# A change to a kernel

A Trainium2 kernel in raw Bass. Each change is traced through the code before it is run; then its result is given, and at the end why.

## The inputs

From the reference program:

~~~python
kernel_name = 'mk_seq_postln_d1_jaxref_r4_817bd3'
~~~

The reference program's inputs, by name, type and shape:

~~~text
L0_attn_x: float32 [4, 2048, 256]
L0_attn_in_proj_w: float32 [1024, 256]
L0_attn_in_proj_b: float32 [1024]
L0_attn_conv_w: float32 [512, 4]
L0_attn_conv_b: float32 [512]
L0_attn_A_log: float32 [16, 512]
L0_attn_D: float32 [512]
L0_attn_x_proj_w: float32 [96, 512]
L0_attn_dt_proj_w: float32 [512, 64]
L0_attn_dt_proj_b: float32 [512]
L0_attn_out_proj_w: float32 [256, 512]
L0_attn_out_proj_b: float32 [256]
L0_ffn_gate_w: float32 [256, 16]
L0_ffn_gate_b: float32 [16]
L0_ffn_shared_wg: float32 [256, 128]
L0_ffn_shared_wu: float32 [256, 128]
L0_ffn_shared_wd: float32 [128, 256]
L0_ffn_experts_wg: float32 [16, 256, 128]
L0_ffn_experts_wu: float32 [16, 256, 128]
L0_ffn_experts_wd: float32 [16, 128, 256]
~~~

## The kernel

This version passes the check below. Parts that the changes do not touch are left out, as marked.

~~~python
from contextlib import ExitStack
import concourse.bass as bass
from concourse import mybir
F32 = mybir.dt.float32
BF16 = mybir.dt.bfloat16
U32 = mybir.dt.uint32
ALU = mybir.AluOpType
ACT = mybir.ActivationFunctionType
P = 128
T = 512
NB, L, DM = 4, 2048, 256
NW = L // T
UNITS = NB * NW
DI = 512
CH = DI // P
KT = DM // P
# ... lines 17 to 20 left out
TT = T // P
EPS = 1e-5
NE = 16
# ... lines 24 to 34 left out
SLOTS = 4
# ... lines 36 to 38 left out
ND, NF = KINDS.count("d"), KINDS.count("f")
STATE = [KINDS[:j].count("d") if k == "d" else ND + KINDS[:j].count("f") for j, k in enumerate(KINDS)]
def count(unit, per, add):
    j, k = unit
    return per * k + add if isinstance(j, int) and j == 0 else j * (2 * per) + (per * k + add)
def number(unit):
    return count(unit, 1, 0)
# ... lines 46 to 48 left out
def later(unit, n=1):
    return (unit[0], unit[1] + n)
# ... lines 51 to 56 left out
def wait(eng, sem, value):
    if not isinstance(value, int) or value > 0:
        eng.wait_ge(sem, value)
ROWS = UNITS * T
# ... lines 61 to 67 stand in the diff
        def sb(name, shape, dt=F32):
            return self.stack.enter_context(nc.sbuf_tensor(name, shape, dt))
# ... lines 70 to 72 left out
        self.b_gate = self.dt_out[RANK:, DM + P:DM + P + NE]
        self.w_out = sb("w_out", [P, CH, DM])
        self.w_gate = sb("w_gate", [P, KT, NE])
# ... lines 76 to 82 stand in the diff
        self.spread = sb("spread", [P, TT])
        self.shift = self.stats[:, :, 0]
        self.score = sb("score", [P, TT, NE])
        self.top = sb("top", [P, TT, 8])
# ... lines 87 to 92 left out
        self.place_f = sb("place_f", [P, 2, TT])
# ... lines 94 to 101 stand in the diff
    return v.unsqueeze(1).to_broadcast([P, n, NE])
# ... lines 103 to 108 stand in the diff
            return ctx.enter_context(nc.sbuf_tensor(name, shape, dt))
        def psum(name, shape):
            return ctx.enter_context(nc.psum_tensor(name, shape, F32))
        def sem(name):
            return ctx.enter_context(nc.semaphore(name))
# ... lines 114 to 125 left out
        ident = kept.ident
# ... lines 127 to 131 left out
        steps = sb("steps_of", [P, P])
        b_steps = sb("b_steps", [P, NF, TT, P])
        bc_tok = sb("bc_tok", [P, TT, 2 * NS])
        x_rows = sb("x_conv_rows", [P, CH, TT, P])
# ... lines 136 to 145 left out
        x_tok = kept.x_tok
# ... lines 147 to 156 left out
        x1_t = y_gated[:, CH - KT:]
# ... lines 158 to 163 left out
        bias = hc[0:2 * 32 + 1, 0, 0, 0:DM]
        bias_rest = hc[0:2 * 32 + 1, 0, 0, DM:]
        y_ps = psum("y_ps", [P, 2, T])
# ... lines 167 to 178 left out
        ends_in = sem("ends_in")
# ... lines 180 to 188 stand in the diff
        shifts_ready = sem("shifts_ready")
# ... lines 190 to 224 left out
        norm_step = sem("norm_step")
# ... lines 226 to 248 left out
        NEXT = ["x0", "x1", "x2", "x3", "c0", "c1", "c2", "c3", "low", "bc", "d0", "d1", "T0", "T1", "z0", "z1"]
        OWN = ["d2", "d3", "T2", "T3", "r0", "r1", "r2", "r3", "z2", "z3"]
# ... lines 251 to 271 left out
            def has(self, tile):
                return tile in self.tiles
# ... lines 274 to 278 left out
        FIRST = len(NEXT)
# ... lines 280 to 282 left out
        second = Plan(NEXT + OWN, FIRST)
# ... lines 284 to 323 left out
        def whole(eng, unit_program):
# ... lines 325 to 328 left out
            unit_program((0, UNITS - 1), last)
        EARLY = ["w_in", "b_in"]
        SMALL = ["taps", "a_log", "b_conv", "b_dt"]
# ... lines 332 to 337 stand in the diff
        block = ctx.enter_context(nc.Block())
        @block.sync
        def _(sp):
# ... lines 341 to 373 left out
            def unit_program(u, plan):
                nq = (u[1] + 1) % 2
                for i in range(PAIRS):
# ... lines 377 to 383 left out
# ... lines 384 to 390 stand in the diff
                        emptied_all(sp, plan, u, ["t1"])
                        sp.dma_start(d["x1_t"][number(later(u, -1))], x1_t).then_inc(x1_t_out, 16)
# ... lines 393 to 408 left out
        def _(pool):
# ... lines 410 to 419 left out
            nc.gpsimd.affine_select(out=ident[:], in_=ident[:], compare_op=ALU.not_equal, fill=1.0, base=0,
                                    pattern=[[-1, P]], channel_multiplier=1).then_inc(ident_ready, 1)
            for n, (fill, base) in enumerate(((1.0, 0), (-1.0, 1))):
                wait(pool, steps_ready, n)
                nc.gpsimd.affine_select(out=steps[:], in_=steps[:], compare_op=ALU.not_equal, fill=fill, base=base,
                                        pattern=[[-1, P]], channel_multiplier=1).then_inc(steps_ready, 1)
# ... lines 426 to 429 left out
            nc.gpsimd.iota(kept.place[:], pattern=[[P, 2 * TT]], base=SPARE, channel_multiplier=1).then_inc(routing_made, 1)
# ... lines 431 to 436 stand in the diff
            IDS_AT, CANDIDATES_AT, PLACES_AT, PLACES_SEEN = 46, 53, 58, 61
            def find_candidates(u, plan):
                pool.wait_ge(x1_t_out, count(u, 16, 0))
                emptied_all(pool, plan, u, ["pf"])
                nc.gpsimd.tensor_tensor(kept.candidates.rearrange("p a t e -> p a (t e)"),
# ... lines 442 to 451 stand in the diff
# ... lines 452 to 464 left out
            def add_relu(n, c):
                pool.wait_ge(softplus_step, count(n, LOGS, log_step(c, FACTORS - 1)))
                nc.gpsimd.tensor_tensor(dt[:, c], dt[:, c], poly[:, c % 2], ALU.add).then_inc(dt_ready, 1)
# ... lines 468 to 473 stand in the diff
                        pool.wait_ge(route, count(later(u, -1), ROUTE, ROUTE))
                    pu, pi = before(u, i, 1)
                    if on_pool(pi) and not (plan is second and i == 0):
# ... lines 477 to 486 left out
                    if m in ADD_RELU_AT:
                        c = ADD_RELU_AT[m]
                        if c >= 2:
# ... lines 490 to 497 stand in the diff
# ... lines 498 to 504 left out
        def _(act):
# ... lines 506 to 554 left out
            def tile(u, plan, t):
# ... lines 556 to 599 left out
                elif kind == "d":
# ... lines 601 to 609 left out
                    nc.scalar.activation(dt[:, c], work[:, bank], ACT.Relu,
                                         bias=b_dt[:, c:c + 1]).then_inc(emptied[bank], 1)
# ... lines 612 to 614 left out
            def squared(n, g, k):
# ... lines 616 to 622 left out
                if k == 1:
# ... lines 624 to 634 stand in the diff
            def halo_in(n):
                nc.scalar.activation(x_in[:, :, 0:HALO], halo[:, batch(n)], ACT.Copy).then_inc(halo_moved, 1)
            def halo_out(u):
                nc.scalar.activation(halo[:, batch(later(u))], x_in[:, :, T:], ACT.Copy).then_inc(halo_moved, 1)
            def normalise(pu):
                shift = kept.shift
                act.wait_ge(norm_step, count(pu, NORM, NORM))
                for tt in range(TT):
                    one = nc.scalar.activation(shift[:, tt:tt + 1], mean_var[:, tt, 0:1], ACT.Copy, scale=spread[:, tt:tt + 1])
                one.then_inc(shifted, 1)
                act.wait_ge(shifted, count(pu, 2, 1))
                nc.scalar.activation(shift, shift, ACT.Copy, scale=-1.0).then_inc(shifted, 1)
                act.wait_ge(shifted, count(pu, 2, 2))
                for tt in range(TT):
                    nc.scalar.activation(x_tok[:, tt], x_tok[:, tt], ACT.Identity, scale=spread[:, tt:tt + 1],
                                         bias=kept.shift[:, tt:tt + 1]).then_inc(normed, 1)
# ... lines 651 to 661 left out
            def weave(u, plan, m):
# ... lines 663 to 676 left out
                if plan.has("c0") and m in (26, 42):
                    half = 0 if m == 26 else 2
# ... lines 679 to 686 stand in the diff
# ... lines 687 to 875 left out
        def _(dve):
# ... lines 877 to 999 left out
            def normalise(pu):
                dve.wait_ge(std_ready, count(pu, 1, 1))
                nc.vector.reciprocal(spread, spread).then_inc(norm_step, 1)
# ... lines 1003 to 1101 left out
            whole(dve, unit_program)
# ... lines 1103 to 1108 stand in the diff
LAST = UNITS - 1
# ... lines 1110 to 1122 left out
def moe(nc, d):
    kept = d["kept"]
    with kept.stack, ExitStack() as ctx:
        def sb(name, shape, dt=F32):
            return ctx.enter_context(nc.sbuf_tensor(name, shape, dt))
        def sem(name):
# ... lines 1129 to 1144 stand in the diff
        silu = sb("silu", [P, 2, T])
        hidden = sb("hidden", [P, 2, T])
        following = kept.following
# ... lines 1148 to 1154 left out
        past = sb("past", [NE, SLOT_TILES])
        owner_f = sb("owner_f", [1, SLOT_TILES])
# ... lines 1157 to 1177 stand in the diff
        turn_ps = banks[:, 2:4]
# ... lines 1179 to 1187 left out
        y_ps = banks[:, 5:7]
        g_ps, u_ps = banks[:, 0:2], banks[:, 2:4]
        d_ps = [banks[:, 4 + 2 * q:6 + 2 * q].rearrange("p a t -> p (a t)").rearrange("p (a f) -> p a f", a=TT) for q in range(2)]
        experts_in = sem("experts_in")
        x_last_in = sem("x_last_in")
        made = sem("moe_constants_made")
        out_made = sem("out_made")
        norm_step = sem("last_norm_step")
# ... lines 1196 to 1200 left out
        route = sem("last_route")
        counted = sem("counted")
# ... lines 1203 to 1208 stand in the diff
        ends_made = sem("ends_made")
# ... lines 1210 to 1216 stand in the diff
        e_silu_ready = sem("e_silu_ready")
        e_hidden_ready = sem("e_hidden_ready")
# ... lines 1219 to 1224 stand in the diff
        silu_ready = sem("silu_ready")
# ... lines 1226 to 1241 stand in the diff
            with eng.Fori(1, BODIES - 1) as r:
                for c in range(BODY):
# ... lines 1244 to 1246 left out
        def tile_no(r, c):
            return r * BODY + c
        block = ctx.enter_context(nc.Block())
        @block.sync
        def _(sp):
            sp.dma_start(x_tok[:], d["x_tok"][LAST]).then_inc(x_last_in, 16)
            sp.dma_start(w_up[:, 0:6], d["w_up"][:, 0:6]).then_inc(experts_in, 16)
            sp.dma_start(w_down[:], d["w_down"]).then_inc(experts_in, 16)
# ... lines 1255 to 1261 stand in the diff
            for reg in pad_regs:
                at = sp.snap(reg, min_val=0, max_val=SPARE - P)
                sp.dma_start(d["x_rows"][bass.ds(at, P)], zeros[:]).then_inc(padded, 16)
            sp.wait_ge(scattered_before, 16 * 2 * TT)
            sp.wait_ge(scattered, 16 * 2 * TT)
            sp.wait_ge(padded, 16 * NE)
            sp.wait_ge(spare_zeroed, 16)
            sp.wait_ge(step, OWNERS_AT)
            row_regs = [sp.alloc_register(f"row{c}") for c in range(2 * BODY)]
# ... lines 1271 to 1339 stand in the diff
            nc.scalar.activation(spread[:], spread[:], ACT.Sqrt).then_inc(std_ready, 1)
            act.wait_ge(turned, 1)
            nc.scalar.activation(x1_t[:, LAST, 0], turn_ps[:, 0], ACT.Copy).then_inc(x1_t_last, 1)
            act.wait_ge(logits_made, 1)
            score = kept.score[:].rearrange("p t e -> p (t e)")
# ... lines 1345 to 1350 stand in the diff
                    act.wait_ge(y_made, tile_no(r, c) - 1)
# ... lines 1352 to 1362 left out
            def gate(i):
                act.wait_ge(up_ready, i + 1)
# ... lines 1365 to 1378 stand in the diff
# ... lines 1379 to 1411 left out
            pe.wait_ge(step, 8)
            nc.tensor.matmul(owner_ps, lane_one[0:NE], past[:], start=True, stop=True)
            nc.tensor.matmul(row_ps, jump_of[:], past[:], start=True, stop=True).then_inc(owners_made, 1)
# ... lines 1415 to 1428 stand in the diff
                if k is None or k >= 2:
                    pe.wait_ge(e_hidden_ready, tile_no(r, c) - 1)
# ... lines 1431 to 1447 left out
            def body(r, k0):
                owners = load_owners(r)
                for c in range(BODY):
                    k = None if k0 is None else k0 + c
                    old = None if k0 is None else k - 2
                    if old is None or old >= 0:
                        turn_hidden(r, c - 2, old)
                    if k is None or k + 1 < SLOT_TILES:
                        if c + 1 < BODY:
                            turn_slots(r, c + 1, None if k is None else k + 1)
                        else:
                            turn_slots(r + 1, 0, None if k is None else k + 1)
                    up_slots(r, c, k, owners[c])
                    if old is None or old >= 0:
                        down_slots(r, c - 2, old, owners[c - 2])
                return owners
# ... lines 1464 to 1472 left out
            def up(i):
# ... lines 1474 to 1476 left out
                for o, at in ((g_ps, 0), (u_ps, IF)):
                    for k in range(KT):
                        one = nc.tensor.matmul(o[:, i % 2], w_up[:, SHARED, k, at:at + IF], x1_t[:, i, k], start=(k == 0), stop=(k == KT - 1))
# ... lines 1480 to 1491 stand in the diff
            for i in range(UNITS):
                if i + 1 < UNITS:
# ... lines 1494 to 1496 left out
        def _(dve):
            AX = mybir.AxisListType.X
# ... lines 1499 to 1518 left out
            for tt in range(TT):
                tok = x_tok[:, tt]
                V.tensor_scalar(tok, tok, mean_var[:, tt, 0:1], spread[:, tt:tt + 1], ALU.subtract, ALU.mult).then_inc(norm_step, 1)
            dve.wait_ge(turned, 2)
# ... lines 1523 to 1528 stand in the diff
            dve.wait_ge(route, 1)
# ... lines 1530 to 1543 left out
            V.tensor_copy(following, ahead_ps[:, TT * NE:]).then_inc(ahead_used, 1)
            dve.wait_ge(ahead_used, 2)
            V.tensor_reduce(kept.place_f[:], kept.candidates, AX, ALU.add).then_inc(route, 1)
# ... lines 1547 to 1556 stand in the diff
                done_steps[0] += 1
                dve.wait_ge(step, done_steps[0])
            dve.wait_ge(made, MADE)
# ... lines 1560 to 1574 left out
            done(V.tensor_copy(owner[:, BEHIND:], owner_f[:]))
            done(V.memset(owner[:, 0:BEHIND], 0))
# ... lines 1577 to 1601 stand in the diff
                    dve.wait_ge(e_up, tile_no(r, c) - 3)
                V.tensor_copy(xt[:, c % 4], xt_ps[:, c % 2, 0:DM]).then_inc(xt_ready, 1)
            def gate_hidden(r, c, k):
                dve.wait_ge(e_silu_ready, tile_no(r, c) + 1)
# ... lines 1606 to 1628 stand in the diff
# ... lines 1629 to 1631 left out
                V.tensor_tensor(hidden[:, i % 2], silu[:, i % 2], u_ps[:, i % 2], ALU.mult).then_inc(hidden_ready, 1)
            def mix(i):
# ... lines 1634 to 1671 stand in the diff
# ... lines 1672 to 1700 left out
    d["x_rows"] = nc.dram_tensor("x_rows", (SLOT_ROWS, DM), F32, kind="Internal").ap()
    d["y_rows"] = nc.dram_tensor("y_rows", (SLOT_TILES * P, DM), F32, kind="Internal").ap()
# ... lines 1703 to 1708 left out
~~~

## The check

Each version is built for the chip and then run in the instruction-level simulator with its race detector on. The run must end, and the outputs must be finite and agree with the reference within bounds. A version can fail by a data race, a semaphore race, a deadlock, NaN or inf, wrong values, a read of memory that it has not written, or a refusal by the build. The simulator fills memory that was never written with NaN and refuses most reads of bytes that still belong to an earlier tile.

## Change 1, to the kernel above

~~~diff
--- before.py
+++ after.py
@@ -61,7 +61,11 @@
 TILES = ROWS // P
 REGION = ROWS + P
 SPARE = NE * REGION
+PLANE = ROWS + P
+HOME, OTHER, SUM = DM, DM + 1, DM + 2
+ROW = DM + 3
 ROUTE = 8
+COLUMNS = 5
 class Kept:
     def __init__(self, nc):
         self.stack = ExitStack()
@@ -76,7 +80,9 @@
         self.ident = sb("ident", [P, P])
         self.tri = sb("tri", [P, P], BF16)
         self.full = sb("full", [P, P], BF16)
-        self.x_tok = sb("x_tok", [P, TT, DM])
+        self.rows = sb("x_tok", [P, TT, ROW])
+        self.x_tok = self.rows[:, :, 0:DM]
+        self.home_steps = sb("home_steps", [P, 2, TT])
         self.y_gated = sb("y_gated", [P, CH, T])
         self.stats = sb("stats", [P, TT, 6])
         self.mean_var = sb("mean_var", [P, TT, 2])
@@ -94,8 +100,6 @@
         self.place = sb("place", [P, 2, TT], U32)
         self.ahead = sb("ahead", [P, TT + 1, NE])
         self.following = self.ahead[:, TT]
-        self.best = sb("best", [P, 2, TILES])
-        self.slot_f = sb("slot_f", [P, 2, TILES])
 def over_experts(v, n):
     return v.unsqueeze(2).to_broadcast([P, n, NE])
 def over_tiles(v, n):
@@ -103,6 +107,8 @@
 def mamba(nc, d):
     d["kept"] = kept = Kept(nc)
     d["x1_t"] = nc.dram_tensor("x1_t_rows", (UNITS, P, KT, T), F32, kind="Internal").ap()
+    d["x_rows"] = nc.dram_tensor("slot_rows", (SLOT_ROWS, ROW), F32, kind="Internal").ap()
+    d["y_planes"] = nc.dram_tensor("y_planes", (2 * PLANE, DM), F32, kind="Internal").ap()
     bc_dram = nc.dram_tensor("bc_rows", (2, 2 * NS, T), F32, kind="Internal").ap()
     with ExitStack() as ctx:
         def sb(name, shape, dt=F32):
@@ -180,9 +186,9 @@
         x1_t_out = sem("x1_t_out")
         routing_made = sem("routing_made")
         score_ready = sem("score_ready")
-        noted = sem("noted")
         route = sem("route")
         scattered = sem("scattered")
+        columns = sem("columns")
         ident_ready = sem("ident_ready")
         steps_ready = sem("steps_ready")
         zeroed = sem("zeroed")
@@ -332,6 +338,8 @@
         LATER = ["w_dt", "w_out", "b_out", "w_gate", "b_gate"]
         holders = dict(w_in=w_in, w_dt=w_dt, w_out=w_out, b_out=b_out, w_gate=w_gate, b_gate=b_gate, b_in=b_in, taps=taps,
                        b_conv=b_conv, b_dt=b_dt, a_log=a_log)
+        SCATTER_AT = (1, 2, 3, 4, 8, 9, 10, 11)
+        FIRST_AT, SECOND_AT = SCATTER_AT[0] - 1, SCATTER_AT[TT] - 1
         ADD_RELU_AT = {9: 2, 13: 3, 58: 0, 62: 1}
         def log_step(c, k):
             return c // 2 * 2 * FACTORS + 2 * k + c % 2 + 1
@@ -384,7 +392,7 @@
                     nu, ni = after(u, i, 4)
                     if plain(ni) and not (plan is last and nu != u):
                         load_b(nu, ni)
-                    if i == 4 and plan is not second:
+                    if i == SCATTER_AT[-1] // 2 + 1 and plan is not second:
                         sp.wait_ge(scattered, count(u, 16 * 2 * TT, 0))
                         sp.dma_start(x_tok[:], d["x_tok"][number(later(u, -1))]).then_inc(x_tok_in, 16)
                     if i == 16 and plan is not second:
@@ -431,6 +439,11 @@
             pool.wait_ge(routing_made, 4)
             nc.gpsimd.affine_select(out=kept.tri[:], in_=kept.tri[:], compare_op=ALU.is_ge, fill=1.0, base=0,
                                     pattern=[[-1, P]], channel_multiplier=1).then_inc(routing_made, 1)
+            nc.gpsimd.memset(kept.home_steps[:, 0], float(T - PLANE)).then_inc(columns, 1)
+            nc.gpsimd.memset(kept.home_steps[:, 1], float(PLANE)).then_inc(columns, 1)
+            nc.gpsimd.memset(kept.top[:], 1.0).then_inc(columns, 1)
+            nc.gpsimd.iota(kept.rows[:, :, HOME], pattern=[[P, TT]], base=PLANE - 2 * T, channel_multiplier=1,
+                           allow_small_or_imprecise_dtypes=True).then_inc(columns, 1)
             for held, pattern in ((kept.experts[:], [[1, NE]]), (kept.following, [[REGION, NE]])):
                 nc.gpsimd.iota(held, pattern=pattern, base=0, channel_multiplier=0,
                                allow_small_or_imprecise_dtypes=True).then_inc(routing_made, 1)
@@ -442,10 +455,19 @@
                                         kept.chosen[:, :, 0:TT].rearrange("p a t e -> p a (t e)"),
                                         kept.ahead[:, 0:TT].rearrange("p t e -> p (t e)").unsqueeze(1).to_broadcast([P, 2, TT * NE]),
                                         ALU.mult).then_inc(route, 1)
-            def scatter(n):
-                tt, r = divmod(n, 2)
+            def first_columns(u):
+                wait(pool, columns, count(later(u, -1), COLUMNS, 4))
+                nc.gpsimd.tensor_tensor(kept.rows[:, :, HOME], kept.rows[:, :, HOME], kept.home_steps[:, 0], ALU.add).then_inc(columns, 1)
+                nc.gpsimd.tensor_copy(kept.rows[:, :, OTHER], kept.top[:, :, 1]).then_inc(columns, 1)
+                nc.gpsimd.tensor_tensor(kept.rows[:, :, SUM], kept.top[:, :, 0], kept.top[:, :, 1], ALU.add).then_inc(columns, 1)
+            def second_columns(u):
+                pool.wait_ge(scattered, count(later(u, -1), 16 * 2 * TT, 16 * TT))
+                nc.gpsimd.tensor_tensor(kept.rows[:, :, HOME], kept.rows[:, :, HOME], kept.home_steps[:, 1], ALU.add).then_inc(columns, 1)
+                nc.gpsimd.tensor_copy(kept.rows[:, :, OTHER], kept.top[:, :, 0]).then_inc(columns, 1)
+            def scatter(u, n):
+                r, tt = divmod(n, TT)
                 nc.gpsimd.indirect_dma_start(d["x_rows"], bass.IndirectOffsetOnAxis(kept.place[:, r, tt:tt + 1], 0),
-                                             x_tok[:, tt], None).then_inc(scattered, 16)
+                                             kept.rows[:, tt], None).then_inc(scattered, 16)
             def make_u(u, i, e):
                 n = plain_pairs(i)
                 if e == 0:
@@ -468,6 +490,10 @@
             def unit_program(u, plan):
                 for m in range(ITEMS):
                     i, e = divmod(m, 2)
+                    if plan is not second and m == SCATTER_AT[0]:
+                        pool.wait_ge(columns, count(later(u, -1), COLUMNS, 7))
+                    if plan is not second and m == SCATTER_AT[TT]:
+                        pool.wait_ge(columns, count(later(u, -1), COLUMNS, 9))
                     if plan is not second and m in (IDS_AT, PLACES_AT):
                         pool.wait_ge(route, count(later(u, -1), ROUTE, 2 if m == IDS_AT else 7))
                     if plan is not second and m == PLACES_SEEN:
@@ -490,8 +516,12 @@
                             add_relu(u, c)
                         elif plan is not last:
                             add_relu(later(u), c)
-                    if plan is not second and m < 2 * TT:
-                        scatter(m)
+                    if plan is not second and m == FIRST_AT:
+                        first_columns(u)
+                    if plan is not second and m == SECOND_AT:
+                        second_columns(u)
+                    if plan is not second and m in SCATTER_AT:
+                        scatter(u, SCATTER_AT.index(m))
             for c in range(2):
                 add_relu((0, 0), c)
             for i in range(2):
@@ -624,11 +654,6 @@
                     wait(act, dt_ready, count(n, CH, 2 * g))
                 root, _, _ = ATANH[k - 1]
                 nc.scalar.activation(out[:], square[:], ACT.Square, scale=root, bias=shifts[:, k:k + 1]).then_inc(square_ready, 1)
-            def note(u):
-                at = bass.ds(number(later(u, -1)) * TT, TT)
-                act.wait_ge(route, count(later(u, -1), ROUTE, ROUTE))
-                nc.scalar.activation(kept.slot_f[:, :, at], kept.place_f[:], ACT.Copy).then_inc(noted, 1)
-                nc.scalar.activation(kept.best[:, :, at], kept.top[:, :, 0:2].rearrange("p t r -> p r t"), ACT.Copy).then_inc(noted, 1)
             def root(pu):
                 act.wait_ge(norm_step, count(pu, NORM, 11))
                 nc.scalar.activation(spread, spread, ACT.Sqrt).then_inc(std_ready, 1)
@@ -679,8 +704,6 @@
                     emptied_all(act, plan, u, [f"c{c}" for c in (half, half + 1)])
                     two = x_conv[:, nq, half:half + 2]
                     nc.scalar.activation(two, two, ACT.Silu).then_inc(x_conv_ready, 1)
-                if m == 61 and plan.has("pf"):
-                    note(u)
                 if m == 19 and plan.has("o0"):
                     root(later(u, -1))
                 if plan.has("d2"):
@@ -1103,6 +1126,8 @@
             for c in (CH - 2, CH - 1):
                 make_gated((0, UNITS - 1), c)
 GROUP = 4
+BODY = 2 * GROUP
+PAIR = 2
 SLOT_TILES = 2 * TILES + NE
 SLOT_ROWS = SPARE + NE * P
 SHARED = NE
@@ -1129,16 +1154,15 @@
             return ctx.enter_context(nc.semaphore(name))
         w_up = sb("w_up", [P, NE + 1, KT, 2 * IF])
         w_down = sb("w_down", [P, NE + 1, DM])
-        ident, best, slot_f = kept.ident, kept.best, kept.slot_f
+        ident = kept.ident
         y_gated = kept.y_gated
-        x_tok = sb("x_last", [P, TT, DM])
+        last_rows = sb("x_last", [P, 2, TT, ROW])
+        x_tok = last_rows[:, 0, :, 0:DM]
         stats, mean_var, spread = kept.stats, kept.mean_var, kept.spread
-        twice = sb("twice", [P, P])
-        zeros = sb("zeros", [P, DM])
+        zeros = sb("zeros", [P, ROW])
         steps = sb("steps", [P, TILES])
         tile_seq = sb("tile_seq", [P, SLOT_TILES])
         region_of = sb("region_of", [P, 1])
-        region = sb("region", [P, NE])
         lane_one = sb("lane_one", [P, 1])
         x1_t = sb("x1_t", [P, UNITS, KT, T])
         mixed_rows = sb("mixed_rows", [P, 4, TT, DM])
@@ -1157,21 +1181,19 @@
         row_f = sb("row_f", [1, SLOT_TILES])
         owner = sb("owner", [1, BEHIND + SLOT_TILES], U32)
         row = sb("row", [1, SLOT_TILES + 2 * GROUP], U32)
-        jump = sb("jump", [P, NE])
-        used = sb("used", [P, NE])
-        table = sb("table", [P, TILES, NE])
-        lost = sb("lost", [P, TILES])
-        result = sb("result", [P, 2, TILES], U32)
+        home = sb("home", [P, BODY], U32)
+        weight = sb("weight", [P, BODY])
         moe_mean_var = sb("moe_mean_var", [P, 2, TT, 2])
         moe_stats = sb("moe_stats", [P, 2, TT, 6])
         moe_spread = sb("moe_spread", [P, 2, TT])
+        moe_shift = sb("moe_shift", [P, 2, TT])
         NG = 4
-        gathered = sb("gathered", [P, NG, TT, 2, DM])
-        room = gathered[:].rearrange("p n t r f -> p n (t r f)")
-        x_slots = room[:, 0].rearrange("p (g c f) -> p g c f", g=2, c=GROUP)
-        y_slots = room[:, 1].rearrange("p (g c f) -> p g c f", g=2, c=GROUP)
-        xt = room[:, 2, 0:4 * DM].rearrange("p (a f) -> p a f", a=4)
-        small = room[:, 3].rearrange("p (a f) -> p a f", a=16)
+        gathered = sb("gathered", [P, NG, 2, TT, DM])
+        room = gathered[:].rearrange("p n r t f -> p (n r t f)")
+        y_slots = room[:, 0:BODY * DM].rearrange("p (c f) -> p c f", c=BODY)
+        xt = room[:, BODY * DM:(BODY + 4) * DM].rearrange("p (a f) -> p a f", a=4)
+        small = room[:, (BODY + 4) * DM:(BODY + 8) * DM].rearrange("p (a f) -> p a f", a=8)
+        x_slots = room[:, (BODY + 8) * DM:(BODY + 8) * DM + BODY * ROW].rearrange("p (c f) -> p c f", c=BODY)
         e_silu, e_hidden, e_hidden_t = small[:, 0:2], small[:, 2:4], small[:, 4:6]
         banks = ctx.enter_context(nc.psum_tensor("banks", [P, 8, T], F32))
         o_ps = banks[:, 0:2].rearrange("p a t -> p (a t)").rearrange("p (a f) -> p a f", a=TT)
@@ -1203,6 +1225,8 @@
         ahead_used = sem("ahead_used")
         scattered = sem("last_scattered")
         scattered_before = sem("scattered_before")
+        columns = sem("last_columns")
+        copied = sem("x_last_copied")
         spare_zeroed = sem("spare_zeroed")
         padded = sem("padded")
         following_turned = sem("following_turned")
@@ -1210,7 +1234,7 @@
         owners_made = sem("owners_made")
         step = sem("table_step")
         x1_t_in = [sem(f"x1_t_in{q}") for q in range(4)]
-        x_slots_in = [sem(f"x_slots_in{q}") for q in range(2)]
+        x_slots_in = [sem(f"x_slots_in{q}") for q in range(BODY // PAIR)]
         xt_made = sem("xt_made")
         xt_ready = sem("xt_ready")
         e_up = sem("e_up")
@@ -1219,6 +1243,7 @@
         ht_made = sem("ht_made")
         ht_ready = sem("ht_ready")
         y_made = sem("y_made")
+        homes_ready = sem("homes_ready")
         y_ready = sem("y_ready")
         y_stored = [sem(f"y_stored{q}") for q in range(2)]
         up_ready = sem("up_ready")
@@ -1226,16 +1251,17 @@
         hidden_ready = sem("hidden_ready")
         down_ready = sem("down_ready")
         gathered_in = [sem(f"gathered_in{q}") for q in range(NG)]
+        planes_added = sem("planes_added")
         mixed = sem("mixed")
         norm = sem("moe_norm_step")
         std = sem("moe_std_ready")
+        out_ready = sem("out_ready")
         out_stored = [sem(f"out_stored{q}") for q in range(4)]
-        MOE_NORM = 2 * TT + 3 + TT
+        MOE_NORM = 2 * TT + 3
         MADE = 8
         LAST_NORM = 3 + 2 * TT + 2 + TT
-        BODY = 2 * GROUP
         BODIES = SLOT_TILES // BODY
-        PADS_AT, OWNERS_AT, RESULTS_AT = 1, 13, 27
+        PADS_AT, OWNERS_AT = 1, 13
         def tiles(eng, program):
             for c in range(BODY):
                 program(0, c, c)
@@ -1255,7 +1281,7 @@
             sp.dma_start(w_up[:, 6:], d["w_up"][:, 6:]).then_inc(experts_in, 16)
             sp.wait_ge(made, MADE)
             sp.dma_start(d["x_rows"][SPARE:].rearrange("(s p) f -> p s f", p=P),
-                         zeros[:].unsqueeze(1).to_broadcast([P, NE, DM])).then_inc(spare_zeroed, 16)
+                         zeros[:].unsqueeze(1).to_broadcast([P, NE, ROW])).then_inc(spare_zeroed, 16)
             sp.wait_ge(step, PADS_AT)
             pad_regs = [sp.alloc_register(f"pad{e}") for e in range(NE)]
             sp.load(pad_regs, pad[0:1, 0:NE])
@@ -1271,69 +1297,89 @@
             def rows_of(r):
                 sp.load(row_regs, row[0:1, bass.ds(r * BODY, 2 * BODY)])
                 return [sp.snap(reg, min_val=0, max_val=SLOT_ROWS - P) for reg in row_regs]
-            def load(rows, g):
-                for c in range(GROUP):
-                    sp.dma_start(x_slots[:, g, c], d["x_rows"][bass.ds(rows[g * GROUP + c], P)]).then_inc(x_slots_in[g], 16)
-            def store(r, g):
-                sp.wait_ge(y_ready, r * BODY + (g + 1) * GROUP)
-                sp.dma_start(d["y_slots"][:, bass.ds(r * BODY + g * GROUP, GROUP)], y_slots[:, g]).then_inc(y_stored[g], 16)
-            def body(r, more, begin=False):
+            def load(rows, q):
+                for c in range(q * PAIR, (q + 1) * PAIR):
+                    sp.dma_start(x_slots[:, c], d["x_rows"][bass.ds(rows[c], P)]).then_inc(x_slots_in[q], 16)
+            def body(r, begin=False):
                 rows = rows_of(r)
                 if begin:
-                    load(rows, 0)
-                    load(rows, 1)
-                for g in range(2):
-                    if more:
-                        sp.wait_ge(xt_made, r * BODY + (g + 1) * GROUP)
-                        load(rows[BODY:], g)
-                    store(r, g)
-            body(0, True, True)
+                    for q in range(BODY // PAIR):
+                        load(rows, q)
+                for q in range(BODY // PAIR):
+                    sp.wait_ge(y_ready, r * BODY + (q + 1) * PAIR)
+                    load(rows[BODY:], q)
+            body(0, True)
             with sp.Fori(1, BODIES - 1) as r:
-                body(r, True)
-            body(BODIES - 1, False)
+                body(r)
+            def load_planes(i):
+                if i >= NG:
+                    sp.wait_ge(mixed, i - NG + 1)
+                for r in range(2):
+                    rows = d["y_planes"][r * PLANE + i * T:r * PLANE + (i + 1) * T].rearrange("(t p) f -> p t f", p=P)
+                    sp.dma_start(gathered[:, i % NG, r], rows).then_inc(gathered_in[i % NG], 16)
+            for g in range(2):
+                sp.wait_ge(y_stored[g], 16 * GROUP * BODIES)
+            for i in range(NG):
+                load_planes(i)
             for i in range(UNITS):
-                sp.wait_ge(norm, (i + 1) * MOE_NORM)
+                if i + NG < UNITS:
+                    load_planes(i + NG)
+                sp.wait_ge(out_ready, (i + 1) * TT)
                 sp.dma_start(d["out"][i], mixed_rows[:, i % 4]).then_inc(out_stored[i % 4], 16)
             for q in range(4):
                 sp.wait_ge(out_stored[q], 16 * (UNITS // 4))
         @block.gpsimd
         def _(pool):
-            for tt in range(TT):
-                for r in range(2):
+            def scatter(rows, r, done):
+                for tt in range(TT):
                     nc.gpsimd.indirect_dma_start(d["x_rows"], bass.IndirectOffsetOnAxis(kept.place[:, r, tt:tt + 1], 0),
-                                                 kept.x_tok[:, tt], None).then_inc(scattered_before, 16)
-            nc.gpsimd.memset(zeros[:], 0.0).then_inc(made, 1)
+                                                 rows[:, tt], None).then_inc(done, 16)
+            nc.gpsimd.tensor_tensor(kept.rows[:, :, HOME], kept.rows[:, :, HOME], kept.home_steps[:, 0], ALU.add).then_inc(columns, 1)
+            nc.gpsimd.tensor_copy(kept.rows[:, :, OTHER], kept.top[:, :, 1]).then_inc(columns, 1)
+            nc.gpsimd.tensor_tensor(kept.rows[:, :, SUM], kept.top[:, :, 0], kept.top[:, :, 1], ALU.add).then_inc(columns, 1)
+            pool.wait_ge(columns, 3)
+            scatter(kept.rows, 0, scattered_before)
+            nc.gpsimd.memset(zeros[:, 0:DM], 0.0).then_inc(made, 1)
+            nc.gpsimd.iota(zeros[:, HOME:HOME + 1], pattern=[[0, 1]], base=ROWS, channel_multiplier=1,
+                           allow_small_or_imprecise_dtypes=True).then_inc(made, 1)
+            nc.gpsimd.memset(zeros[:, OTHER:], 1.0).then_inc(made, 1)
             nc.gpsimd.memset(lane_one[:], 1.0).then_inc(made, 1)
             nc.gpsimd.iota(steps[:], pattern=[[P, TILES]], base=0, channel_multiplier=0,
                            allow_small_or_imprecise_dtypes=True).then_inc(made, 1)
+            pool.wait_ge(scattered_before, 16 * TT)
+            nc.gpsimd.tensor_tensor(kept.rows[:, :, HOME], kept.rows[:, :, HOME], kept.home_steps[:, 1], ALU.add).then_inc(columns, 1)
+            nc.gpsimd.tensor_copy(kept.rows[:, :, OTHER], kept.top[:, :, 0]).then_inc(columns, 1)
+            pool.wait_ge(columns, 5)
+            scatter(kept.rows, 1, scattered_before)
             nc.gpsimd.iota(tile_seq[:], pattern=[[1, SLOT_TILES]], base=0, channel_multiplier=0,
-                           allow_small_or_imprecise_dtypes=True).then_inc(made, 1)
-            nc.gpsimd.iota(region[:], pattern=[[REGION, NE]], base=0, channel_multiplier=0,
                            allow_small_or_imprecise_dtypes=True).then_inc(made, 1)
             nc.gpsimd.iota(region_of[:], pattern=[[0, 1]], base=0, channel_multiplier=REGION,
                            allow_small_or_imprecise_dtypes=True).then_inc(made, 1)
-            nc.gpsimd.tensor_tensor(twice[:], ident[:], ident[:], ALU.add).then_inc(made, 1)
             nc.gpsimd.memset(row[:, SLOT_TILES:], 0).then_inc(made, 1)
+            for r in range(2):
+                nc.gpsimd.iota(last_rows[:, r, :, HOME], pattern=[[P, TT]], base=r * PLANE + LAST * T, channel_multiplier=1,
+                               allow_small_or_imprecise_dtypes=True).then_inc(columns, 1)
+            pool.wait_ge(route, 1)
+            for r in range(2):
+                nc.gpsimd.tensor_copy(last_rows[:, r, :, OTHER], kept.top[:, :, 1 - r]).then_inc(columns, 1)
+                nc.gpsimd.tensor_tensor(last_rows[:, r, :, SUM], kept.top[:, :, 0], kept.top[:, :, 1], ALU.add).then_inc(columns, 1)
+            pool.wait_ge(columns, 5 + 2 + 4)
+            pool.wait_ge(copied, 1)
             pool.wait_ge(route, 6)
-            for tt in range(TT):
-                for r in range(2):
-                    nc.gpsimd.indirect_dma_start(d["x_rows"], bass.IndirectOffsetOnAxis(kept.place[:, r, tt:tt + 1], 0),
-                                                 x_tok[:, tt], None).then_inc(scattered, 16)
-            for i in range(LAST):
-                pool.wait_ge(e_up, 4 + 8 * i)
-                wait(pool, x1_t_in[i % 4], 16 * (i // 4))
-                nc.gpsimd.dma_start(x1_t[:, i], d["x1_t"][i]).then_inc(x1_t_in[i % 4], 16)
-            pool.wait_ge(step, RESULTS_AT)
-            for q in range(2):
-                pool.wait_ge(y_stored[q], 16 * BODIES)
-            for t in range(TILES):
-                i, tt = divmod(t, TT)
-                if tt == 0 and i >= 2:
-                    pool.wait_ge(mixed, (i - 1) * 2 * TT)
-                for r in range(2):
-                    nc.gpsimd.indirect_dma_start(
-                        gathered[:, i % NG, tt, r], None, d["y_rows"],
-                        bass.IndirectOffsetOnAxis(result[:, r, t:t + 1], 0)).then_inc(gathered_in[i % NG], 16)
+            for r in range(2):
+                scatter(last_rows[:, r], r, scattered)
+            for k in range(SLOT_TILES):
+                i, early = divmod(k - 4, 8)
+                if early == 0 and 0 <= i < LAST:
+                    wait(pool, x1_t_in[i % 4], 16 * (i // 4))
+                    nc.gpsimd.dma_start(x1_t[:, i], d["x1_t"][i]).then_inc(x1_t_in[i % 4], 16)
+                c = k % BODY
+                pool.wait_ge(y_ready, k + 1)
+                nc.gpsimd.indirect_dma_start(d["y_planes"], bass.IndirectOffsetOnAxis(home[:, c:c + 1], 0),
+                                             y_slots[:, c], None).then_inc(y_stored[c // GROUP], 16)
+            for i in range(UNITS):
+                pool.wait_ge(gathered_in[i % NG], 16 * 2 * (i // NG + 1))
+                nc.gpsimd.tensor_tensor(gathered[:, i % NG, 0], gathered[:, i % NG, 0], gathered[:, i % NG, 1], ALU.add).then_inc(planes_added, 1)
         @block.scalar
         def _(act):
             act.wait_ge(norm_step, 4 + 2 * TT)
@@ -1345,6 +1391,8 @@
             nc.scalar.activation(score, logits_ps, ACT.Exp, scale=-1.0).then_inc(exp_ready, 1)
             act.wait_ge(exp_ready, 1)
             nc.scalar.activation(score, score, ACT.Copy, scale=-1.0, bias=-1.0).then_inc(exp_ready, 1)
+            act.wait_ge(norm_step, LAST_NORM)
+            nc.scalar.activation(last_rows[:, 1, :, 0:DM], x_tok, ACT.Copy).then_inc(copied, 1)
             def hidden_t(r, c, k):
                 act.wait_ge(ht_made, tile_no(r, c) + 1)
                 if k is None or k >= 2:
@@ -1365,14 +1413,23 @@
                 wait(act, hidden_ready, i - 1)
                 nc.scalar.activation(silu[:, i % 2], g_ps[:, i % 2], ACT.Silu).then_inc(silu_ready, 1)
             def root(i):
-                act.wait_ge(norm, i * MOE_NORM + 2 * TT + 2)
+                act.wait_ge(norm, i * MOE_NORM + 2 * TT + 1)
                 nc.scalar.activation(moe_spread[:, i % 2], moe_spread[:, i % 2], ACT.Sqrt).then_inc(std, 1)
+            def normalise(i):
+                q, rows = i % 2, mixed_rows[:, i % 4]
+                act.wait_ge(norm, (i + 1) * MOE_NORM)
+                for tt in range(TT):
+                    nc.scalar.activation(rows[:, tt], rows[:, tt], ACT.Identity, scale=moe_spread[:, q, tt:tt + 1],
+                                         bias=moe_shift[:, q, tt:tt + 1]).then_inc(out_ready, 1)
             gate(0)
             gate(1)
             for i in range(UNITS):
+                root(i)
+                if i > 0:
+                    normalise(i - 1)
                 if i + 2 < UNITS:
                     gate(i + 2)
-                root(i)
+            normalise(LAST)
         @block.tensor
         def _(pe):
             for tt in range(TT):
@@ -1415,14 +1472,13 @@
             pe.wait_ge(experts_in, 48)
             pe.wait_ge(step, OWNERS_AT)
             def turn_slots(r, c, k):
-                group = c // GROUP
-                if c % GROUP == 0:
-                    pe.wait_ge(x_slots_in[group], (r + 1) * (16 * GROUP))
+                if c % PAIR == 0:
+                    pe.wait_ge(x_slots_in[c // PAIR], (r + 1) * (16 * PAIR))
                 if k is None or k >= 2:
                     pe.wait_ge(xt_ready, tile_no(r, c) - 1)
                 for h in range(KT):
                     one = nc.tensor.transpose(xt_ps[:, c % 2, h * P:(h + 1) * P],
-                                              x_slots[:, group, c % GROUP, h * P:(h + 1) * P], ident[:])
+                                              x_slots[:, c, h * P:(h + 1) * P], ident[:])
                 one.then_inc(xt_made, 1)
             def up_slots(r, c, k, e):
                 pe.wait_ge(xt_ready, tile_no(r, c) + 1)
@@ -1480,12 +1536,10 @@
                 one.then_inc(up_ready, 1)
             def down(i):
                 pe.wait_ge(hidden_ready, i + 1)
-                wait(pe, mixed, (i - 1) * 2 * TT)
+                wait(pe, mixed, i - 1)
                 for tt in range(TT):
                     at = slice(tt * P, (tt + 1) * P)
-                    nc.tensor.matmul(d_ps[i % 2][:, tt], hidden[:, i % 2, at], w_down[:, SHARED], start=True, stop=False)
-                    for k in range(KT):
-                        one = nc.tensor.matmul(d_ps[i % 2][:, tt, k * P:(k + 1) * P], x1_t[:, i, k, at], twice[:], start=False, stop=(k == KT - 1))
+                    one = nc.tensor.matmul(d_ps[i % 2][:, tt], hidden[:, i % 2, at], w_down[:, SHARED], start=True, stop=True)
                 one.then_inc(down_ready, 1)
             pe.wait_ge(y_ready, SLOT_TILES)
             up(0)
@@ -1523,6 +1577,7 @@
             V.tensor_copy(x1_t[:, LAST, 1], turn_ps[:, 1]).then_inc(x1_t_last, 1)
             top, top_at = kept.top, kept.top_at
             dve.wait_ge(exp_ready, 2)
+            dve.wait_ge(columns, 5)
             for tt in range(TT):
                 one = V.max(top[:, tt], kept.score[:, tt])
             one.then_inc(route, 1)
@@ -1547,10 +1602,7 @@
             dve.wait_ge(route, 5)
             dve.wait_ge(scattered_before, 16 * 2 * TT)
             V.tensor_copy(kept.place[:], kept.place_f[:]).then_inc(route, 1)
-            at = slice(LAST * TT, UNITS * TT)
-            V.tensor_copy(slot_f[:, :, at], kept.place_f[:]).then_inc(route, 1)
-            V.tensor_copy(best[:, :, at], top[:, :, 0:2].rearrange("p t r -> p r t")).then_inc(route, 1)
-            dve.wait_ge(route, 8)
+            dve.wait_ge(route, 6)
             done_steps = [0]
             def done(one):
                 one.then_inc(step, 1)
@@ -1577,25 +1629,6 @@
             done(V.scalar_tensor_tensor(out=row_f[:], in0=tile_seq[0:1], scalar=float(P), in1=row_ps, op0=ALU.mult, op1=ALU.add))
             done(V.tensor_copy(row[:, 0:SLOT_TILES], row_f[:]))
             assert done_steps[0] == OWNERS_AT
-            by_tile = table[:].rearrange("p t e -> p (t e)").rearrange("p (e t) -> p e t", e=NE)
-            done(V.tensor_tensor(used[:], following, region[:], ALU.subtract))
-            done(V.tensor_tensor(by_tile, used[:].unsqueeze(2).to_broadcast([P, NE, TILES]),
-                                 steps[:].unsqueeze(1).to_broadcast([P, NE, TILES]), ALU.is_gt))
-            done(V.tensor_reduce(used[:], by_tile, AX, ALU.add))
-            done(V.tensor_scalar(jump[:], used[:], -float(P), float(REGION), ALU.mult, ALU.add))
-            for r in range(2):
-                done(V.scalar_tensor_tensor(out=table[:], in0=over_experts(slot_f[:, r], TILES), scalar=float(REGION),
-                                            in1=over_tiles(region[:], TILES), op0=ALU.subtract, op1=ALU.is_ge))
-                done(V.tensor_tensor(table[:], table[:], over_tiles(jump[:], TILES), ALU.mult))
-                done(V.tensor_reduce(lost[:], table[:], AX, ALU.add))
-                done(V.tensor_tensor(slot_f[:, r], slot_f[:, r], lost[:], ALU.subtract))
-                if r == 1:
-                    done(V.tensor_copy(result[:], slot_f[:]))
-            assert done_steps[0] == RESULTS_AT - 1
-            done(V.tensor_tensor(lost[:], best[:, 0], best[:, 1], ALU.add))
-            done(V.reciprocal(lost[:], lost[:]))
-            for r in range(2):
-                done(V.tensor_tensor(best[:, r], best[:, r], lost[:], ALU.mult))
             def take_turned(r, c, k):
                 dve.wait_ge(xt_made, tile_no(r, c) + 1)
                 if k is None or k >= 4:
@@ -1606,23 +1639,35 @@
                 if k is None or k >= 2:
                     dve.wait_ge(ht_made, tile_no(r, c) - 1)
                 V.tensor_tensor(e_hidden[:, c % 2], e_silu[:, c % 2], gu_ps[:, c % 2, IF:2 * IF], ALU.mult).then_inc(e_hidden_ready, 1)
-            def take_y(r, c, k):
+            def find_homes(r, c, k):
                 group = c // GROUP if c >= 0 else 1
+                pair = slice(c % BODY, c % BODY + PAIR)
                 dve.wait_ge(y_made, tile_no(r, c) + 1)
                 if c % GROUP == 0 and (k is None or k >= BODY):
-                    dve.wait_ge(y_stored[group], (r if c >= 0 else r - 1) * 16)
-                V.tensor_copy(y_slots[:, group, c % GROUP], y_ps[:, c % 2, 0:DM]).then_inc(y_ready, 1)
+                    dve.wait_ge(y_stored[group], (r if c >= 0 else r - 1) * (16 * GROUP))
+                V.reciprocal(weight[:, pair], x_slots[:, pair, SUM]).then_inc(homes_ready, 1)
+                V.tensor_copy(home[:, pair], x_slots[:, pair, HOME]).then_inc(homes_ready, 1)
+                dve.wait_ge(homes_ready, r * (3 * BODY // PAIR) + 3 * c // PAIR + 1)
+                V.tensor_tensor(weight[:, pair], x_slots[:, pair, OTHER], weight[:, pair], ALU.mult).then_inc(homes_ready, 1)
+            def take_y(r, c, k):
+                dve.wait_ge(y_made, tile_no(r, c) + 1)
+                dve.wait_ge(homes_ready, r * (3 * BODY // PAIR) + 3 * (c // PAIR + 1))
+                V.scalar_tensor_tensor(out=y_slots[:, c % BODY], in0=y_ps[:, c % 2, 0:DM], scalar=weight[:, c % BODY:c % BODY + 1],
+                                       in1=x_slots[:, c % BODY, 0:DM], op0=ALU.mult, op1=ALU.add).then_inc(y_ready, 1)
             def program(r, c, k):
                 if k is None or k + 1 < SLOT_TILES:
                     if c + 1 < BODY:
                         take_turned(r, c + 1, None if k is None else k + 1)
                     else:
                         take_turned(r + 1, 0, None if k is None else k + 1)
+                if c % PAIR == 0 and (k is None or k >= 2):
+                    find_homes(r, c - 2, None if k is None else k - 2)
                 gate_hidden(r, c, k)
                 if k is None or k >= 2:
                     take_y(r, c - 2, None if k is None else k - 2)
             take_turned(0, 0, 0)
             tiles(dve, program)
+            find_homes(BODIES - 1, BODY - PAIR, SLOT_TILES - PAIR)
             for k in (SLOT_TILES - 2, SLOT_TILES - 1):
                 take_y(BODIES - 1, k - (BODIES - 1) * BODY, k)
             def gate_shared(i):
@@ -1634,38 +1679,33 @@
                 q, rows = i % 2, mixed_rows[:, i % 4]
                 at = i * MOE_NORM
                 dve.wait_ge(down_ready, i + 1)
-                dve.wait_ge(gathered_in[i % NG], 16 * 2 * TT * (i // NG + 1))
+                dve.wait_ge(planes_added, i + 1)
                 wait(dve, out_stored[i % 4], 16 * (i // 4))
-                for r in range(2):
-                    wait(dve, mixed, i * 2 * TT + r * TT)
-                    for tt in range(TT):
-                        V.scalar_tensor_tensor(out=rows[:, tt], in0=gathered[:, i % NG, tt, r],
-                                               scalar=best[:, 1 - r, i * TT + tt:i * TT + tt + 1],
-                                               in1=d_ps[q][:, tt] if r == 0 else rows[:, tt],
-                                               op0=ALU.mult, op1=ALU.add).then_inc(mixed, 1)
-                dve.wait_ge(mixed, (i + 1) * 2 * TT)
+                V.tensor_tensor(rows, d_ps[q], gathered[:, i % NG, 0], ALU.add).then_inc(mixed, 1)
+                dve.wait_ge(mixed, i + 1)
                 for tt in range(TT):
                     V.bn_stats(moe_stats[:, q, tt], rows[:, tt]).then_inc(norm, 1)
-                dve.wait_ge(norm, at + TT)
-                V.memset(moe_spread[:, q], EPS).then_inc(norm, 1)
                 for tt in range(TT):
+                    dve.wait_ge(norm, at + tt + 1)
                     V.bn_aggr(moe_mean_var[:, q, tt], moe_stats[:, q, tt]).then_inc(norm, 1)
-                dve.wait_ge(norm, at + 2 * TT + 1)
-                V.tensor_tensor(moe_spread[:, q], moe_spread[:, q], moe_mean_var[:, q, :, 1], ALU.add).then_inc(norm, 1)
-            def normalise(i):
-                q, rows = i % 2, mixed_rows[:, i % 4]
+                dve.wait_ge(norm, at + 2 * TT)
+                wait(dve, out_ready, (i - 1) * TT)
+                V.tensor_scalar(moe_spread[:, q], moe_mean_var[:, q, :, 1], EPS, None, ALU.add).then_inc(norm, 1)
+            def finish(i):
+                q, at = i % 2, i * MOE_NORM
                 dve.wait_ge(std, i + 1)
                 V.reciprocal(moe_spread[:, q], moe_spread[:, q]).then_inc(norm, 1)
-                dve.wait_ge(norm, i * MOE_NORM + 2 * TT + 3)
-                for tt in range(TT):
-                    V.tensor_scalar(rows[:, tt], rows[:, tt], moe_mean_var[:, q, tt, 0:1], moe_spread[:, q, tt:tt + 1],
-                                    ALU.subtract, ALU.mult).then_inc(norm, 1)
+                dve.wait_ge(norm, at + 2 * TT + 2)
+                V.scalar_tensor_tensor(out=moe_shift[:, q], in0=moe_mean_var[:, q, :, 0], scalar=-1.0, in1=moe_spread[:, q],
+                                       op0=ALU.mult, op1=ALU.mult).then_inc(norm, 1)
             gate_shared(0)
             for i in range(UNITS):
                 if i + 1 < UNITS:
                     gate_shared(i + 1)
+                if i > 0:
+                    finish(i - 1)
                 mix(i)
-                normalise(i)
+            finish(LAST)
 def kernel(**inputs):
     import numpy as np
     import concourse.bacc as bacc
~~~

### Trace

1. Hunks in order.
   - Constants: PLANE, HOME/OTHER/SUM, ROW=259, COLUMNS=5.
   - `Kept`: x_tok becomes a view of `rows` [P,4,259]; `home_steps` is added; best and slot_f go.
   - mamba: `slot_rows` and `y_planes` in DRAM; sem `noted` replaced by `columns`.
   - SCATTER_AT; sp loads x_tok at pair 6 instead of 4.
   - Pool: initial columns, first_columns, second_columns, scatter in two halves. ACT: `note` removed.
   - moe buffers: last_rows, zeros [P,259], home, weight, moe_shift, and a new split of `room`.
   - moe sems: columns, copied, four x_slots_in, homes_ready, planes_added, out_ready. MOE_NORM=11.
   - sp: pair loads, plane loads. Pool: scatter columns, y scatters, plane adds. ACT: copy, normalise. PE: pair waits, down without `twice`. DVE: find_homes, weighted take_y, one-add mix, finish.

2. HOME values. The iota gives PLANE-2T+128tt+p. At unit 1, first_columns adds T-PLANE, giving -T, and second_columns adds PLANE. At unit 2 the result is 0. Does unit u scatter unit u-2? The place iota starts at `base=SPARE`, so the first set (u=1) is a dummy into the spare area, and u=2 carries unit 0 with home 0. At u=15 it is unit 13; moe adds T-PLANE once more and reaches 14T. The numbers agree.

3. `columns` counts. Initial 4. Unit 1 waits 4, adds 3, and waits 5·0+7=7 at m=1; it adds 2 and waits 9 at m=8. Unit 2 waits 5+4=9. second_columns at m=7 waits `scattered` 128(u-1)+64, the full count of the first four scatters. Closed.

4. Can first_columns(u+1) overwrite HOME while the second four scatters of u are in flight? It has no scattered wait. But Pool waits `route` for count(later(u,-1), ROUTE, ROUTE) at PLACES_SEEN=61. That routing follows the x_tok load, which sp issues only after `sp.wait_ge(scattered, count(u, 16 * 2 * TT, 0))`. The same chain keeps DVE from writing `top` before Pool has read it. `kept.top` is memset before its first read. The sp load at pair 6 follows the scatter at m=11, pair 5. Closed. Lines initialising the x part of `rows` are left out.

5. Removed `note`: it read place_f and top, wrote slot_f and best, and incremented `noted`. No printed wait uses `noted` any more.

6. Space. last_rows adds 4192 bytes; table, result, lost, twice, region, jump and used give back over 5500, and best and slot_f 1024. `room` has 8192 floats: y_slots to 2048, xt to 3072, small (8x128) to 4096, x_slots to 4096+2072=6168. It fits.

7. moe Pool start. `made`: zeros memset, HOME iota, OTHER memset, lane_one, steps, tile_seq, region_of, row = 8 = MADE. `columns`: 3, then 5, then 2 iotas and 4 more = 11, matching `5 + 2 + 4`. DVE waits columns 5 before `V.max`, and Pool reaches 5 without DVE. ACT waits LAST_NORM = 3+8+2+4 = 17; sqrt waits 12, the reciprocal makes 13, the four normalises 17. Pool waits `copied` before scattering last_rows.

8. Do slot loads overwrite data in use? sp waits `y_ready, r * BODY + (q + 1) * PAIR` before refilling pair q. take_y, the last reader, posts that count, and the transposes come earlier through y_made. PE waits (r+1)·32 on the pair's semaphore, two DMAs of 16. The last prefetch is at r=16 for body 17, row entries 128..143. Closed.

9. find_homes counts, three per pair. r=0, c=0: wait 1, take_y waits 3. r=5, c=-2: 60-3+1=58, take_y waits 60; the pair is 6:8. Final call r=17, c=6: 204+9+1=214. The reciprocal posts first on an in-order engine, so the weight product reads finished data. Overwriting `home` is covered by `y_stored[group]` at 64r, tested when c%4==0, so pair 2:4 is covered by the same wait.

10. Deadlock from find_homes standing before gate_hidden(k)? It needs y_made of k-2. PE reaches down_slots(k-2) after turn_slots(k+1) and up_slots(k), whose needs are xt_ready for k and e_hidden_ready for k-2, both posted earlier by DVE. take_turned(k+1) also precedes find_homes. No cycle in the printed lines; the ACT tile order is left out.

11. Weights. score = -(1+exp(-x)), so the share of r is top[1-r]/(top0+top1); OTHER is top 1 for r=0 and top 0 for r=1. Each slot adds its x row, and two slots give the 2·x that `twice` gave. Pads hold x=0, OTHER=SUM=1, so no division by zero. scalar_tensor_tensor has one PSUM tensor and one SBUF tensor, which the Trainium skill's PSUM page allows.

12. Do y scatters collide? Token homes are unique: r·PLANE + token. Pad rows carry `base=ROWS` plus lane, so a tile has no repeat within its own DMA. Different tiles do share rows ROWS..ROWS+127: 144 slot tiles against 128 full ones leave partial or spare tiles, and tile k+1 is scattered after only `y_ready`, with no wait on scatter k. The Trainium skill's DMA page says two DMAs on one queue are not ordered, so these writes overlap unordered. Plane reads cover rows 0..ROWS-1 of each plane only, so no value depends on them. Whether the detector resolves the rows of an indirect write is not shown: the old scatters into x_rows ran unordered beside register-addressed pad writes, so it does not take the whole tensor. This stays open as a race on rows never read.

13. Plane stage. sp waits both y_stored at 16·4·18=1152, all 72 scatters each, before overwriting `room`. gathered_in waits 32 per trip with both DMAs complete; reload waits mixed i-3. planes_added precedes mix. down waits mixed i-1, which frees d_ps[i%2]. Each half-bank matmul is a single start=True group, so cleared bits do no harm.

14. Norm counts: 4 stats, 4 aggr, 1 add = 9 = root's wait; reciprocal 10, shift 11. finish(i-1) precedes mix(i), so base 11i holds. moe_spread[q] is overwritten after out_ready (i-1)·4, that is after normalise(i-2); moe_shift is covered too. ACT runs root(i), normalise(i-1), gate(i+2). gate_shared(i+1) needs gate(i+1), issued in ACT trip i-1 after root(i-1), which needs mix(i-1), already issued. At i=15, normalise(LAST) needs 176 from finish(LAST). sp at i waits mixed i+1 and out_ready 4(i+1); mix(i+1) needs planes loaded at trip i-3 and output i-3 stored. No cycle.

15. Pool x1_t loads: k=4,12,...,116 give i=0..14; x1_t is its own buffer, so the lost e_up wait protected nothing.

16. Weighing: every count, value and reuse traced closes. The riskiest new access is the unordered pad-row writes of y_planes. No line orders them, yet no value depends on them, so the only threat is the race detector. A pass is the likelier forecast, with a data race as the alternative.

Verdict before the run: it passes the check (chance of passing: 66 in 100).

### Result

The version failed with a data race.

~~~text
RaceCondition: Single-core race (core 0)
WRITE(y_planes) without proper synchronization with prior op WRITE(y_planes) that updates y_stored1 to 48, but this WRITE only waited on y_stored1 >= 0. Both are SDMA packets (numbered per (queue, engine) ring, over the whole run, in the order their producers registered them): prior is packet #143 on SWDGE queue 0 (qPoolDynamic) engine 8; current is packet #148 on SWDGE queue 0 (qPoolDynamic) engine 6: different SDMA engines of one queue, and nothing but a waited semaphore orders packets across engines. Remedy: wait the earlier DMA's semaphore before issuing the later one, or keep every packet [cut]
Prior Instruction I-11223 :  PL DMACopy out=[dt.float32@y_planes_set:[[256, 16640], [1, 256]]] in=[dt.float32@gathered_set+1536:[[8192, 128], [1, 256]], dt.uint32@home_set+6:[[8, 128], [1, 1]], R[Pool_last_index_11221]] queue=qPoolDynamic mode=Copy oob_is_err=True cce_op=AluOpType.bypass single_packet=False ant_dge_precooked=False  update:S[y_stored1]+=16
Current Instruction I-11243 :  PL DMACopy out=[dt.float32@y_planes_set:[[256, 16640], [1, 256]]] in=[dt.float32@gathered_set+768:[[8192, 128], [1, 256]], dt.uint32@home_set+3:[[8, 128], [1, 1]], R[Pool_last_index_11241]] queue=qPoolDynamic mode=Copy oob_is_err=True cce_op=AluOpType.bypass single_packet=False ant_dge_precooked=False  update:S[y_stored0]+=16
~~~

## Trying a fix

Step 12 found it. The prior write is tile 6 (`home_set+6`, `y_stored1` to 48); the current one is tile 11 (`home_set+3`), both reaching pad rows. Pool needs a wait on the preceding scatter before each scatter, keeping `zeros` and `PLANE` unchanged. The message is cut at its remedy.

~~~diff
--- before.py
+++ after.py
@@ -1376,4 +1376,6 @@
                 c = k % BODY
                 pool.wait_ge(y_ready, k + 1)
+                if k > 0:
+                    pool.wait_ge(y_stored[(k - 1) % BODY // GROUP], 16 * ((k - 1) // BODY * GROUP + (k - 1) % GROUP + 1))
                 nc.gpsimd.indirect_dma_start(d["y_planes"], bass.IndirectOffsetOnAxis(home[:, c:c + 1], 0),
                                              y_slots[:, c], None).then_inc(y_stored[c // GROUP], 16)
~~~

Scatter k now waits 48 on `y_stored1` after tile 6, 64 after tile 7 and 80 on `y_stored0` after tile 8, so the chain orders every pair of writes. The awaited scatter is always already issued and needs nothing later, hence no new deadlock. No space is added and the totals stay 1152. The main risk is a fault in the plane stage or in the new norm order, which the first run stopped short of. Chance of passing: 84 in 100.

The patched version passed the check.

The run confirms that one wait on the preceding scatter closes the race, and that the plane stage and norm order behind it pass; the patched version was not run on a chip. The patch cures the fault but orders more than it needs: scatters of token rows with distinct homes are chained too, and overlap between consecutive scatters is given up. The rest of the change stays. The message names tiles 6 and 11 but not the rows they share. That these are pad rows is inferred from the code, in which token homes are distinct. The patch orders every pair of scatters, so its pass does not test that point separately.

## Why change 1 failed

Before the change, sp stored the slots to disjoint slices of `d["y_slots"]`, and pad rows carried no home, so no two stores could meet.

Plane loads never read the shared rows. On a chip the writes race over discarded bytes, so only the checker objects (not run).

The trace in hindsight. Step 12 had the fault: "Different tiles do share rows ROWS..ROWS+127", with no wait between scatters. It then argued that the detector does not take the whole tensor, and left the point open. That argument points the other way: a detector that resolves rows sees that these rows really coincide. The old unordered x_rows writes could pass only where their rows were disjoint, which does not hold for `base=ROWS` in every pad.

Step 16 then turned "no value depends on them" into a forecast of a pass. It named a data race as the alternative, but rated it likelier, without support, that a race on unread bytes is not reported, although the check defines a data race as a failure with no condition on a later reader. The deciding lines are the constant base in the iota and `pool.wait_ge(y_ready, k + 1)`, the only wait in Pool's loop before tile 11 that bears on earlier scatters. Through it Pool inherits DVE's waits on `y_stored`, but before tile 11 these cover only tiles 0 to 3. The first wait that covers tile 6 stands before tile 12.

The recounted sums (homes_ready 214, norm 11 per unit, made 8, columns 11, room 6168 of 8192) hold, and the patched version passes with them unchanged.

To carry over. When padding is sent to a shared dump area by scatters that do not wait for each other, check that each DMA in flight has its own dump rows, or that each scatter is issued only after the completion of every earlier one that may write the same rows. Between two DMAs, a write-write overlap that no wait or explicit drain orders fails this race check even if nobody reads the rows.
